# A change to a kernel

A Trainium2 kernel in Tile for eight cores. Each change is traced through the code before it is run; then its result is given, and at the end why.

## The inputs

From the reference program:

~~~python
kernel_name = 'mk_seq_preln_d1_jaxref_r4_5c19c4'
~~~

The reference program's inputs, by name, type and shape, before any split over the cores:

~~~text
L0_attn_x: bfloat16 [16, 512, 512]
L0_attn_Wq: bfloat16 [256, 512]
L0_attn_Wk: bfloat16 [256, 512]
L0_attn_Wv: bfloat16 [512, 512]
L0_attn_Wog: bfloat16 [512, 512]
L0_attn_Wig: bfloat16 [8, 512]
L0_attn_big: bfloat16 [8]
L0_attn_Wfg: bfloat16 [8, 512]
L0_attn_bfg: bfloat16 [8]
L0_attn_gamma: bfloat16 [8, 64]
L0_attn_Wout: bfloat16 [512, 512]
L0_ffn_w1: bfloat16 [2048, 512]
L0_ffn_b1: bfloat16 [2048]
L0_ffn_w2: bfloat16 [512, 2048]
L0_ffn_b2: bfloat16 [512]
~~~

## The kernel

This version passes the check below.

~~~python
from concourse import bass, mybir
from concourse.kernels.custom_comms.operand import get_peer_info
from concourse.libnrt import PhysicalAddress
from concourse.replica_groups import logical_to_physical_core_id
F32 = mybir.dt.float32
BF16 = mybir.dt.bfloat16
ALU = mybir.AluOpType
ACTF = mybir.ActivationFunctionType
AX = mybir.AxisListType
GROUPS = [list(range(8))]
ALL = ("core_a", "core_b", "hbm")
def input_shard_spec():
    return {
        "L0_attn_x": (ALL, None, None),
        "L0_ffn_w1": (ALL, None),
        "L0_ffn_w2": (None, ALL),
    }
def kernel(tc, ins, outs):
    from contextlib import ExitStack
    with ExitStack() as es:
        _body(tc, ins, outs, es)
def _body(tc, ins, outs, es):
    nc = tc.nc
    out = outs[0]
    ins = {k: v[tuple(slice(None) for _ in v.shape)] for k, v in ins.items()}
    x = ins["L0_attn_x"]
    W = {k: ins["L0_attn_" + k] for k in ("Wq", "Wk", "Wv", "Wog", "Wout", "Wig", "Wfg", "big", "bfg", "gamma")}
    w1, b1, w2, b2 = (ins["L0_ffn_" + k] for k in ("w1", "b1", "w2", "b2"))
    pid = nc.sync.partition_id()
    cst = es.enter_context(tc.sbuf_pool(name="cst", bufs=1))
    big = es.enter_context(tc.sbuf_pool(name="big", bufs=1))
    slotW = es.enter_context(tc.sbuf_pool(name="slotW", bufs=2))
    slotQ = es.enter_context(tc.sbuf_pool(name="slotQ", bufs=2))
    slotC = es.enter_context(tc.sbuf_pool(name="slotC", bufs=2))
    slotX = es.enter_context(tc.sbuf_pool(name="slotX", bufs=3))
    Dp = es.enter_context(tc.sbuf_pool(name="Dp", bufs=8))
    gpool = es.enter_context(tc.sbuf_pool(name="gpool", bufs=1))
    wrk = es.enter_context(tc.sbuf_pool(name="wrk", bufs=2))
    sml = es.enter_context(tc.sbuf_pool(name="sml", bufs=4))
    dram = es.enter_context(tc.tile_pool(name="dram", bufs=1, space=bass.MemoryType.DRAM))
    pmm = es.enter_context(tc.psum_pool(name="pmm", bufs=4))
    pH = es.enter_context(tc.psum_pool(name="pH", bufs=2))
    x_sb = [big.tile([128, 4, 512], BF16, name=f"x_sb{g}") for g in range(2)]
    wrA = slotW.tile([128, 8, 512], BF16, name="wrA", tag="W")
    wrB = slotW.tile([128, 8, 512], BF16, name="wrB", tag="W")
    wraw = {"Wq": wrA[:, 0:2], "Wk": wrA[:, 2:4], "Wv": wrA[:, 4:8], "Wog": wrB[:, 0:4], "Wout": wrB[:, 4:8]}
    wprep = slotC.tile([128, 2, 1024], BF16, name="wprep", tag="C")
    w1r = wprep[:, 0].rearrange("p (n d) -> p n d", n=2)
    w2r = wprep[:, 1].rearrange("p (n f) -> p n f", n=4)
    wg = cst.tile([16, 512], BF16, name="wg")
    gb = cst.tile([16, 1], BF16, name="gb")
    gm = cst.tile([128, 4], BF16, name="gm")
    b1s = cst.tile([128, 16], BF16, name="b1s")
    b2s = cst.tile([128, 512], BF16, name="b2s")
    def load(eng, name):
        eng.dma_start(out=wraw[name], in_=W[name].rearrange("(n p) d -> p n d", p=128))
    for g in range(2):
        for b in range(2):
            nc.sync.dma_start(out=x_sb[g][:, 2 * b:2 * b + 2, :], in_=x[b, 256 * g:256 * g + 256].rearrange("(c p) d -> p c d", p=128))
    nc.scalar.dma_start(out=wg[0:8, :], in_=W["Wig"][:, :])
    nc.scalar.dma_start(out=wg[8:16, :], in_=W["Wfg"][:, :])
    nc.scalar.dma_start(out=w1r, in_=w1.rearrange("(n p) d -> p n d", p=128))
    nc.scalar.dma_start(out=w2r, in_=w2.rearrange("(n p) f -> p n f", p=128))
    load(nc.sync, "Wq")
    load(nc.sync, "Wk")
    load(nc.sync, "Wv")
    load(nc.sync, "Wog")
    load(nc.sync, "Wout")
    nc.sync.dma_start(out=gm[:], in_=W["gamma"].flatten().rearrange("(k p) -> p k", p=128))
    nc.sync.dma_start(out=b1s[:], in_=b1.rearrange("(k p) -> p k", p=128))
    nc.sync.dma_start(out=b2s[:], in_=b2.partition_broadcast(128))
    nc.scalar.preload_act_table_set("natural_log_exp_and_others")
    ident = cst.tile([128, 128], BF16, name="ident")
    identf = cst.tile([128, 128], F32, name="identf")
    cent = cst.tile([128, 128], BF16, name="cent")
    bmask = cst.tile([128, 4, 65], BF16, name="bmask")
    hm = cst.tile([128, 4], F32, name="hm")
    selE = cst.tile([128, 2, 2, 128], BF16, name="selE")
    Rsel = cst.tile([16, 2, 8, 8], BF16, name="Rsel")
    ones = cst.tile([128, 512], F32, name="ones")
    nhalf = cst.tile([128, 8], F32, name="nhalf")
    c15 = cst.tile([128, 1], F32, name="c15")
    nc.vector.memset(ones[:], 1.0)
    nc.vector.memset(nhalf[:], -0.5)
    nc.vector.memset(c15[:], -15.0)
    ceps = cst.tile([128, 1], F32, name="ceps")
    nc.vector.memset(ceps[:], 1e-5)
    nc.gpsimd.dma_start(out=gb[0:8, :], in_=W["big"].unsqueeze(1))
    nc.gpsimd.dma_start(out=gb[8:16, :], in_=W["bfg"].unsqueeze(1))
    nc.gpsimd.affine_select(out=ident[:], in_=ones[:, 0:128], pattern=[[-1, 128]], compare_op=ALU.is_equal, fill=0.0, base=0, channel_multiplier=1)
    nc.gpsimd.affine_select(out=Rsel[:], in_=ones[0:16, 0:128].rearrange("p (a r h) -> p a r h", a=2, r=8), pattern=[[-8, 2], [0, 8], [-1, 8]], compare_op=ALU.is_equal, fill=0.0, base=0, channel_multiplier=1)
    nc.gpsimd.affine_select(out=identf[:], in_=ones[:, 0:128], pattern=[[-1, 128]], compare_op=ALU.is_equal, fill=0.0, base=0, channel_multiplier=1)
    nc.gpsimd.affine_select(out=selE[:], in_=ones[:].rearrange("p (b j d) -> p b j d", b=2, j=2), pattern=[[-64, 2], [-4, 2], [-1, 4], [0, 32]], compare_op=ALU.is_equal, fill=0.0, base=0, channel_multiplier=1)
    nc.vector.memset(cent[0:64, 0:64], -1.0 / 64)
    nc.vector.memset(cent[0:64, 64:128], 0.0)
    nc.vector.memset(cent[64:128, 0:64], 0.0)
    nc.vector.memset(cent[64:128, 64:128], -1.0 / 64)
    nc.vector.memset(bmask[:], 0.0)
    nc.vector.memset(hm[:], 0.0)
    for h in range(4):
        nc.vector.memset(bmask[32 * h:32 * h + 32, h, :], 1.0)
        nc.vector.memset(hm[32 * h:32 * h + 32, h:h + 1], 1.0)
    state = {"n": 0}
    def evac(dst, src):
        state["n"] += 1
        if state["n"] % 2:
            nc.scalar.copy(out=dst, in_=src)
        else:
            nc.vector.tensor_copy(out=dst, in_=src)
    def acopy(dst, src):
        nc.scalar.copy(out=dst, in_=src)
    def vcopy(dst, src):
        nc.vector.tensor_copy(out=dst, in_=src)
    xnT = [slotX.tile([128, 4, 512], BF16, name=f"xnT{g}", tag="X") for g in range(2)]
    def ln1(g):
        for b in range(2):
            mv = sml.tile([128, 2, 2], F32, name="mv1")
            rs = sml.tile([128, 2], F32, name="rs1")
            for e in range(2):
                st = sml.tile([128, 6], F32, name="st1")
                nc.vector.bn_stats(out=st[:], in_=x_sb[g][:, 2 * b + e, :])
                nc.vector.bn_aggr(out=mv[:, e, :], in_=st[:])
            nc.scalar.activation(out=rs[:], in_=mv[:, :, 1], func=ACTF.Ln, bias=ceps[:, 0:1])
            nc.scalar.activation(out=rs[:], in_=rs[:], func=ACTF.Exp, scale=-0.5)
            for e in range(2):
                i = 2 * b + e
                xn = wrk.tile([128, 512], BF16, name="xn")
                nc.vector.tensor_scalar(out=xn[:], in0=x_sb[g][:, i, :], scalar1=mv[:, e, 0:1], scalar2=rs[:, e:e + 1], op0=ALU.subtract, op1=ALU.mult)
                tp = pmm.tile([128, 4, 128], BF16, name="mm")
                for k in range(4):
                    nc.tensor.transpose(tp[:, k, :], xn[:, 128 * k:128 * k + 128], ident[:])
                acopy(xnT[g][:, :, 128 * i:128 * i + 128], tp[:])
    WT = {}
    for k, n in (("Wq", 2), ("Wk", 2), ("Wv", 4), ("Wog", 4)):
        WT[k] = big.tile([128, 4, 128 * n], BF16, name=k + "T")
    WoutT = big.tile([128, 4, 512], BF16, name="WoutT")
    def wtrans(name, n, rhs, dt_, cp):
        for j in range(n):
            tp = pmm.tile([128, 4, 128], dt_, name="mm")
            for k in range(4):
                blk = wraw[name][:, j, 128 * k:128 * k + 128]
                if dt_ == BF16:
                    nc.tensor.transpose(tp[:, k, :], blk, rhs[:])
                else:
                    nc.tensor.matmul(tp[:, k, :], lhsT=blk, rhs=rhs[:], start=True, stop=True)
            cp(WT[name][:, :, 128 * j:128 * j + 128], tp[:])
    ln1(0)
    gT = big.tile([128, 4, 128], BF16, name="gT")
    tp = pmm.tile([128, 4, 128], F32, name="mm")
    Rs2 = Rsel[:].rearrange("p a r h -> p (a r h)")
    for k in range(4):
        nc.tensor.matmul(tp[:, k, :], lhsT=wg[:, 128 * k:128 * k + 128], rhs=Rs2, start=True, stop=True)
    acopy(gT[:], tp[:])
    gbp = pmm.tile([128, 1], F32, name="mm")
    nc.tensor.matmul(gbp[:], lhsT=Rs2, rhs=gb[:], start=True, stop=True)
    gbf = cst.tile([128, 1], F32, name="gbf")
    nc.scalar.mul(out=gbf[:], in_=gbp[:], mul=2.0 / 15.0)
    nc.vector.tensor_tensor(out=cent[:], in0=cent[:], in1=ident[:], op=ALU.add)
    iv = identf[:].rearrange("p (b r h) -> p b r h", b=2, r=8)
    cm = cst.tile([128, 8], F32, name="cm")
    hsel = cst.tile([128, 8], F32, name="hsel")
    for b in range(2):
        nc.vector.tensor_reduce(out=cm[:, b:b + 1], in_=iv[:, b, 0:3, :], axis=AX.XY, op=ALU.add)
        nc.vector.tensor_reduce(out=cm[:, 2 + b:3 + b], in_=iv[:, b, 3:6, :], axis=AX.XY, op=ALU.add)
    mMb, mBb = (cm[:, 0:1], cm[:, 1:2]), (cm[:, 2:3], cm[:, 3:4])
    cn = cst.tile([128, 4], F32, name="cn")
    mM, mB, nM12, nM2 = (cn[:, i:i + 1] for i in range(4))
    nc.vector.tensor_tensor(out=mM, in0=mMb[0], in1=mMb[1], op=ALU.add)
    nc.vector.tensor_tensor(out=mB, in0=mBb[0], in1=mBb[1], op=ALU.add)
    iv2 = identf[:].rearrange("p (b r h) -> p r b h", b=2, r=8)
    rp = cst.tile([128, 8], F32, name="rp")
    nc.vector.tensor_reduce(out=rp[:], in_=iv2, axis=AX.XY, op=ALU.add)
    nc.vector.scalar_tensor_tensor(out=nM2, in0=rp[:, 2:3], scalar=-1.0, in1=rp[:, 5:6], op0=ALU.mult, op1=ALU.subtract)
    nc.vector.scalar_tensor_tensor(out=nM12, in0=rp[:, 1:2], scalar=-1.0, in1=rp[:, 4:5], op0=ALU.mult, op1=ALU.subtract)
    nc.vector.tensor_tensor(out=nM12, in0=nM12, in1=nM2, op=ALU.add)
    nmM = cst.tile([128, 1], F32, name="nmM")
    nc.vector.tensor_scalar(out=nmM[:], in0=mM, scalar1=-1.0, scalar2=None, op0=ALU.mult)
    nc.vector.tensor_reduce(out=hsel[:], in_=identf[:].rearrange("p (q h) -> p h q", h=8), axis=AX.X, op=ALU.add)
    NG = 512
    zb = big.tile([128, 1], F32, name="zb")
    GT = [big.tile([128, 2, 2, 2, 8], F32, name=f"GT{g}") for g in range(2)]
    e2 = slotX.tile([128, 2, NG], F32, name="e2", tag="X")
    Ebf = gpool.tile([128, NG], BF16, name="Ebf")
    Lb = [gpool.tile([128, NG], BF16, name=f"Lb{b}") for b in range(2)]
    RB = gpool.tile([128, 8, NG], BF16, name="RB")
    R = gpool.tile([128, 3, NG], F32, name="R")
    Rc = R[:].rearrange("p k (c t) -> p k c t", c=4)
    def gate_mm(g):
        gp = pmm.tile([128, 512], F32, name="mm")
        for k in range(4):
            nc.tensor.matmul(gp[:], lhsT=gT[:, k, :], rhs=xnT[g][:, k, :], start=(k == 0), stop=(k == 3))
        for b in range(2):
            for a in range(2):
                nc.scalar.activation(out=e2[64 * b:64 * b + 64, a, 256 * g:256 * g + 256], in_=gp[64 * a:64 * a + 64, 256 * b:256 * b + 256], func=ACTF.Exp, bias=gbf[64 * a:64 * a + 64, 0:1], scale=2.0 / 15.0)
    def gate_chain():
        F = Dp.tile([128, NG], F32, name="F", tag="D")
        M = Dp.tile([128, NG], F32, name="M", tag="D")
        Mc = M[:].rearrange("p (c t) -> p c t", c=4)
        bs = e2[:, 0, :]
        sp = e2[:, 1, :]
        nc.vector.tensor_scalar(out=e2[:, 1, :], in0=e2[:, 1, :], scalar1=1e18, scalar2=None, op0=ALU.min)
        nc.scalar.activation(out=sp, in_=sp, func=ACTF.Ln, bias=1.0)
        nc.vector.tensor_scalar(out=e2[:, 0, :], in0=e2[:, 0, :], scalar1=1e18, scalar2=None, op0=ALU.min)
        nc.scalar.activation(out=sp, in_=sp, func=ACTF.Exp, scale=-1.0)
        nc.scalar.activation(out=sp, in_=sp, func=ACTF.Exp, scale=30.0, bias=c15[:, 0:1])
        nc.scalar.activation(out=sp, in_=sp, func=ACTF.Ln, bias=1.0)
        nc.scalar.activation(out=bs, in_=bs, func=ACTF.Ln, bias=1.0)
        nc.scalar.activation(out=bs, in_=bs, func=ACTF.Exp, scale=-1.0)
        nc.vector.tensor_tensor_scan(out=F[:], data0=sp, data1=sp, initial=15.0, op0=ALU.add, op1=ALU.max)
        nc.vector.scalar_tensor_tensor(out=bs, in0=bs, scalar=-30.0, in1=F[:], op0=ALU.mult, op1=ALU.add)
        nc.vector.tensor_tensor_scan(out=M[:], data0=bs, data1=bs, initial=0.0, op0=ALU.max, op1=ALU.max)
        nc.gpsimd.tensor_tensor(out=Rc[:, 0], in0=bs.rearrange("p (c t) -> p c t", c=4), in1=Mc[:, :, 127:128].to_broadcast([128, 4, 128]), op=ALU.subtract)
        nc.gpsimd.tensor_tensor(out=R[:, 1, :], in0=F[:], in1=M[:], op=ALU.subtract)
        nc.gpsimd.tensor_tensor(out=Rc[:, 2, 1:4, :], in0=Mc[:, 0:3, 127:128].to_broadcast([128, 3, 128]), in1=Mc[:, 1:4, :], op=ALU.subtract)
        v = Dp.tile([128, NG], F32, name="v", tag="D")
        hb = gpool.tile([128, NG], BF16, name="hb")
        nc.vector.tensor_scalar(out=v[:], in0=M[:], scalar1=nmM[:, 0:1], scalar2=None, op0=ALU.mult)
        nc.vector.scalar_tensor_tensor(out=v[:], in0=bs, scalar=mB, in1=v[:], op0=ALU.mult, op1=ALU.add)
        vcopy(hb[:], v[:])
        nc.vector.scalar_tensor_tensor(out=v[:], in0=hb[:], scalar=nM12, in1=v[:], op0=ALU.mult, op1=ALU.add)
        vcopy(hb[:], v[:])
        nc.vector.scalar_tensor_tensor(out=v[:], in0=hb[:], scalar=nM2, in1=v[:], op0=ALU.mult, op1=ALU.add)
        vcopy(hb[:], v[:])
        for b in range(2):
            nc.vector.tensor_scalar(out=Lb[b][:], in0=hb[:], scalar1=mBb[b], scalar2=mMb[b], op0=ALU.mult, op1=ALU.add)
        rb = gpool.tile([128, NG], BF16, name="rb")
        nc.vector.tensor_scalar(out=rb[:], in0=hb[:], scalar1=mM, scalar2=mB, op0=ALU.mult, op1=ALU.add)
        for h in range(8):
            nc.vector.tensor_scalar(out=RB[:, h, :], in0=rb[:], scalar1=hsel[:, h:h + 1], scalar2=None, op0=ALU.mult)
        nc.scalar.activation(out=R[:, 0, :], in_=R[:, 0, :], func=ACTF.Exp)
        nc.scalar.activation(out=R[:, 1, :], in_=R[:, 1, :], func=ACTF.Exp, bias=c15[:, 0:1])
        nc.scalar.activation(out=Ebf[:], in_=R[:, 2, :], func=ACTF.Exp)
        nc.vector.tensor_scalar(out=zb[:], in0=Ebf[:, 0:1], scalar1=0.0, scalar2=None, op0=ALU.mult)
    def gate_T(g):
        gtp = pmm.tile([128, 2, 2, 128], F32, name="mm")
        for kd in range(2):
            for cc in range(2):
                c = 2 * g + cc
                nc.tensor.transpose(gtp[:, kd, cc, :], R[:, kd, 128 * c:128 * c + 128], identf[:])
            vcopy(GT[g][:, kd], gtp[:, kd].rearrange("p c (b r) -> p c b r", b=2)[:, :, :, 0:8])
    Dt = {}
    def decay(g, i):
        b, cc = i // 2, i % 2
        D = Dp.tile([128, 8, 128], BF16, name="D", tag="D")
        Dt[(g, i)] = D
        for j in range(2):
            dps = pmm.tile([128, 4, 128], F32, name="mm")
            nc.tensor.matmul(dps[:], lhsT=Lb[b][:, 128 * (2 * g + cc):128 * (2 * g + cc) + 128], rhs=RB[:, 4 * j:4 * j + 4, 128 * (2 * g + cc):128 * (2 * g + cc) + 128], start=True, stop=True)
            nc.scalar.activation(out=D[:, 4 * j:4 * j + 4, :], in_=dps[:], func=ACTF.Exp)
        nc.gpsimd.affine_select(out=D[:], in_=D[:], pattern=[[0, 8], [1, 128]], compare_op=ALU.is_ge, fill=0.0, base=0, channel_multiplier=-1)
    vaug = [big.tile([128, 4, 8, 65], BF16, name=f"vaug{g}") for g in range(2)]
    kT = [big.tile([128, 2, 512], BF16, name=f"kT{g}") for g in range(2)]
    qE = [big.tile([128, 2, 512], BF16, name=f"qE{g}") for g in range(2)]
    dec = [big.tile([128, 2, 4], F32, name=f"dec{g}") for g in range(2)]
    th = [big.tile([128, 4, 512], BF16, name=f"th{g}") for g in range(2)]
    Qb = [slotQ.tile([128, 2, 4, 512], BF16, name=f"Qb{g}", tag="Q") for g in range(2)]
    qT = {}
    for g in range(2):
        nc.gpsimd.memset(vaug[g][:, :, :, 64:65], 1.0)
    def proj_v(g, i):
        ps = pmm.tile([128, 512], F32, name="mm")
        for k in range(4):
            nc.tensor.matmul(ps[:], lhsT=xnT[g][:, k, 128 * i:128 * i + 128], rhs=WT["Wv"][:, k, :], start=(k == 0), stop=(k == 3))
        acopy(vaug[g][:, i, :, 0:64], ps[:].rearrange("p (h v) -> p h v", h=8))
    def proj_og(g, i):
        ps = pmm.tile([128, 512], F32, name="mm")
        for k in range(4):
            nc.tensor.matmul(ps[:], lhsT=xnT[g][:, k, 128 * i:128 * i + 128], rhs=WT["Wog"][:, k, :], start=(k == 0), stop=(k == 3))
        nc.scalar.activation(out=th[g][:, i, :], in_=ps[:], func=ACTF.Tanh, scale=0.5, bias=zb[:, 0:1])
    def proj_q(g, j):
        if j == 0:
            qT[g] = wrk.tile([128, 2, 512], BF16, name="qT", tag="x1")
        ps = pmm.tile([128, 512], F32, name="mm")
        for k in range(4):
            nc.tensor.matmul(ps[:], lhsT=WT["Wq"][:, k, 128 * j:128 * j + 128], rhs=xnT[g][:, k, :], start=(k == 0), stop=(k == 3))
        nc.scalar.mul(out=qT[g][:, j, :], in_=ps[:], mul=32.0 ** -0.5)
        for h in range(4):
            nc.vector.tensor_scalar(out=Qb[g][:, j, h, :], in0=qT[g][:, j, :], scalar1=hm[:, h:h + 1], scalar2=None, op0=ALU.mult)
    def proj_k(g, j):
        ps = pmm.tile([128, 512], F32, name="mm")
        for k in range(4):
            nc.tensor.matmul(ps[:], lhsT=WT["Wk"][:, k, 128 * j:128 * j + 128], rhs=xnT[g][:, k, :], start=(k == 0), stop=(k == 3))
        evac(kT[g][:, j, :], ps[:])
    def mk_qE(g, j):
        ps = pmm.tile([128, 2, 2, 128], F32, name="mm")
        for b in range(2):
            nc.tensor.matmul(ps[:, b], lhsT=selE[:, b, j, :], rhs=Ebf[:, 256 * g:256 * g + 256], start=True, stop=True)
        nc.vector.tensor_copy(out=dec[g][:, j, :].rearrange("p (b c) -> p b c", b=2), in_=ps[:, :, :, 127])
        nc.vector.tensor_tensor(out=qE[g][:, j, :], in0=qT[g][:, j, :], in1=ps[:].rearrange("p b c t -> p (b c t)"), op=ALU.mult)
    nc.vector.memset(Rc[:, 2, 0, :], 0.0)
    ln1(1)
    gate_mm(0)
    gate_mm(1)
    gate_chain()
    sa = sml.tile([128, 2], F32, name="sa")
    wmine = slotC.tile([128, 2048], BF16, name="wmine", tag="C")
    for i in range(2):
        nc.scalar.activation(out=wmine[:, 1024 * i:1024 * i + 1024], in_=wprep[:, i], func=ACTF.Abs, accum_out=sa[:, i:i + 1])
    sps = pmm.tile([128, 2], F32, name="mm")
    nc.tensor.matmul(sps[0:2, :], lhsT=ones[:, 0:2], rhs=sa[:], start=True, stop=True)
    smine = cst.tile([2, 2], F32, name="smine")
    sall = cst.tile([2, 8, 2], F32, name="sall")
    vcopy(smine[:], sps[0:2, :])
    with tc.collective(replica_groups=GROUPS, shared_outs=[sall[:]], sems=1) as cc:
        inc = cc.remote_dma_broadcast_einops(sall[:], smine[:], remote_sem=cc.sems[0], repeat="R p f -> S p R f")
        cc.wait_inc(cc.sems[0], inc, acquire=[sall[:]])
    thp = pmm.tile([128, 8, 2], F32, name="mm")
    nc.tensor.matmul(thp[:].rearrange("p r f -> p (r f)"), lhsT=ones[0:1, 0:128], rhs=sall[0:1].rearrange("p r f -> p (r f)"), start=True, stop=True)
    thr = cst.tile([128, 2], F32, name="thr")
    nthr = cst.tile([128, 2], F32, name="nthr")
    nc.vector.tensor_reduce(out=thr[:], in_=thp[:].rearrange("p r f -> p f r"), axis=AX.X, op=ALU.add)
    nc.vector.tensor_scalar(out=thr[:], in0=thr[:], scalar1=1.0 / (2048 * 512), scalar2=0.7, op0=ALU.mult, op1=ALU.mult)
    nc.vector.tensor_scalar(out=nthr[:], in0=thr[:], scalar1=-1.0, scalar2=None, op0=ALU.mult)
    wtrans("Wq", 2, ident, BF16, acopy)
    wtrans("Wk", 2, ident, BF16, vcopy)
    for j in range(2):
        proj_q(0, j)
        proj_k(0, j)
    wtrans("Wv", 4, cent, F32, evac)
    for i in range(4):
        proj_v(0, i)
    gate_T(0)
    decay(0, 0)
    decay(0, 2)
    wall = big.tile([128, 8, 2048], BF16, name="wall")
    for i in range(2):
        f = wprep[:, i]
        neg = wmine[:, 1024 * i:1024 * i + 1024]
        nc.vector.tensor_scalar(out=neg, in0=f, scalar1=nthr[:, i:i + 1], scalar2=None, op0=ALU.is_le)
        nc.vector.scalar_tensor_tensor(out=f, in0=f, scalar=thr[:, i:i + 1], in1=neg, op0=ALU.is_ge, op1=ALU.subtract)
        for t in range(2):
            tp = pmm.tile([128, 4, 128], BF16, name="mm")
            if i == 0:
                for k in range(4):
                    nc.tensor.transpose(tp[:, k, :], f[:, 512 * t + 128 * k:512 * t + 128 * k + 128], ident[:])
                acopy(wmine[:, 0:1024].rearrange("p (k f) -> p k f", k=4)[:, :, 128 * t:128 * t + 128], tp[:])
            else:
                for d in range(4):
                    nc.tensor.transpose(tp[:, d, :], f[:, 256 * d + 128 * t:256 * d + 128 * t + 128], ident[:])
                acopy(wmine[:, 1024 + 512 * t:1024 + 512 * t + 512].rearrange("p (k f) -> p k f", k=4), tp[:])
    with tc.collective(replica_groups=GROUPS, shared_outs=[wall[:]], sems=1) as cc:
        inc = cc.remote_dma_broadcast_einops(wall[:], wmine[:], remote_sem=cc.sems[0], repeat="R p f -> S p R f")
        cc.wait_inc(cc.sems[0], inc, acquire=[wall[:]])
    for j in range(2):
        mk_qE(0, j)
    decay(0, 1)
    decay(0, 3)
    gate_T(1)
    wtrans("Wog", 4, ident, BF16, evac)
    for i in range(4):
        proj_og(0, i)
    gmf = cst.tile([128, 4], F32, name="gmf")
    nc.vector.tensor_scalar(out=gmf[:], in0=gm[:], scalar1=0.5, scalar2=None, op0=ALU.mult)
    b1f = cst.tile([128, 16], F32, name="b1f")
    vcopy(b1f[:], b1s[:])
    for vk in range(4):
        tp = pmm.tile([128, 4, 128], BF16, name="mm")
        for j in range(4):
            nc.tensor.transpose(tp[:, j, :], wraw["Wout"][:, j, 128 * vk:128 * vk + 128], ident[:])
        nc.vector.tensor_scalar(out=WoutT[:, vk, :], in0=tp[:].rearrange("p j d -> p (j d)"), scalar1=gmf[:, vk:vk + 1], scalar2=None, op0=ALU.mult)
    xn2T = [slotX.tile([128, 4, 512], BF16, name=f"xn2T{g}", tag="X") for g in range(2)]
    Cs = [None, None]
    def unit(g, i):
        b, cc = i // 2, i % 2
        c = 2 * g + cc
        t0 = 128 * i
        D = Dt[(g, i)]
        S = pH.tile([128, 8, 128], F32, name="hp")
        P = wrk.tile([128, 8, 128], BF16, name="P")
        for j in range(2):
            nc.tensor.matmul(S[:, 4 * j:4 * j + 4, :], lhsT=kT[g][:, j, t0:t0 + 128], rhs=Qb[g][:, j, :, t0:t0 + 128], start=True, stop=True)
        if c < 3:
            kp = pmm.tile([128, 2, 128], BF16, name="mm")
            for j in range(2):
                nc.tensor.transpose(kp[:, j, :], kT[g][:, j, t0:t0 + 128], ident[:])
            kw = wrk.tile([128, 8, 32], BF16, name="kw")
            nc.vector.tensor_tensor(out=kw[:], in0=kp[:].rearrange("p j (h q) -> p (j h) q", h=4), in1=GT[g][:, 0, cc, b, :].unsqueeze(2).to_broadcast([128, 8, 32]), op=ALU.mult)
        nc.vector.tensor_tensor(out=P[:], in0=D[:], in1=S[:], op=ALU.mult)
        yield
        hp = pH.tile([128, 2, 512], F32, name="hp")
        for j in range(2):
            if c > 0:
                nc.tensor.matmul(hp[:, j, 0:260], lhsT=qE[g][:, j, t0:t0 + 128], rhs=Cs[b][1][:, j].rearrange("p h v -> p (h v)"), start=True, stop=False, skip_group_check=True)
            for h in range(4):
                nc.tensor.matmul(hp[:, j, 65 * h:65 * h + 65], lhsT=P[:, 4 * j + h, :], rhs=vaug[g][:, i, 4 * j + h, :], start=(c == 0), stop=(c == 0 or h == 3), skip_group_check=True)
        if c < 3:
            Cf = Cs[b][0] if c else big.tile([128, 2, 4, 65], F32, name=f"Cf{b}")
            Cb = wrk.tile([128, 2, 4, 65], BF16, name=f"Cb{b}")
            for j in range(2):
                kv = pmm.tile([128, 4, 65], F32, name="mm")
                nc.tensor.matmul(kv[:], lhsT=kw[:, 4 * j:4 * j + 4, :].rearrange("p h q -> p (h q)"), rhs=vaug[g][:, i, 4 * j:4 * j + 4, :].rearrange("p h v -> p (h v)"), start=True, stop=True)
                if c == 0:
                    vcopy(Cf[:, j], kv[:])
                else:
                    nc.vector.scalar_tensor_tensor(out=Cf[:, j], in0=Cf[:, j], scalar=dec[g][:, j, i:i + 1], in1=kv[:], op0=ALU.mult, op1=ALU.add)
                nc.gpsimd.tensor_tensor(out=Cb[:, j], in0=Cf[:, j], in1=bmask[:], op=ALU.mult)
            Cs[b] = (Cf, Cb)
        hv = hp[:, :, 0:260].rearrange("p j (h v) -> p j h v", h=4)
        sq = wrk.tile([128, 8, 64], BF16, name="sq")
        nc.scalar.activation(out=sq[:].rearrange("p (j h) v -> p j h v", j=2), in_=hv[:, :, :, 0:64], func=ACTF.Square)
        den = sml.tile([128, 8], F32, name="den")
        dn2 = sml.tile([128, 8], F32, name="dn2")
        ssq = sml.tile([128, 8], F32, name="ssq")
        rs = sml.tile([128, 8], F32, name="rsh")
        denj = den[:].rearrange("p (j h) -> p j h", j=2)
        nc.vector.scalar_tensor_tensor(out=denj, in0=hv[:, :, :, 64], scalar=-1.0, in1=GT[g][:, 1, cc, b, :].rearrange("p (j h) -> p j h", j=2), op0=ALU.mult, op1=ALU.max)
        nc.vector.tensor_tensor(out=denj, in0=hv[:, :, :, 64], in1=denj, op=ALU.max)
        nc.vector.tensor_scalar(out=den[:], in0=den[:], scalar1=1e-6, scalar2=1e-3, op0=ALU.add, op1=ALU.mult)
        nc.vector.tensor_tensor(out=dn2[:], in0=den[:], in1=den[:], op=ALU.mult)
        nc.vector.tensor_reduce(out=ssq[:], in_=sq[:], axis=AX.X, op=ALU.add)
        nc.vector.scalar_tensor_tensor(out=ssq[:], in0=ssq[:], scalar=1.0 / 64, in1=dn2[:], op0=ALU.mult, op1=ALU.add)
        nc.gpsimd.tensor_tensor(out=rs[:], in0=ssq[:], in1=nhalf[:], op=ALU.pow)
        gt = wrk.tile([128, 8, 64], BF16, name="gt")
        nc.vector.scalar_tensor_tensor(out=gt[:], in0=th[g][:, i, :].rearrange("p (h v) -> p h v", h=8), scalar=1.0, in1=rs[:].unsqueeze(2).to_broadcast([128, 8, 64]), op0=ALU.add, op1=ALU.mult)
        ho = wrk.tile([128, 512], BF16, name="ho")
        nc.vector.tensor_tensor(out=ho[:].rearrange("p (j h v) -> p j h v", j=2, h=4), in0=hv[:, :, :, 0:64], in1=gt[:].rearrange("p (j h) v -> p j h v", j=2), op=ALU.mult)
        yield
        hT = wrk.tile([128, 4, 128], BF16, name="hT")
        tp = pmm.tile([128, 4, 128], BF16, name="mm")
        for k in range(4):
            nc.tensor.transpose(tp[:, k, :], ho[:, 128 * k:128 * k + 128], ident[:])
        acopy(hT[:], tp[:])
        yield
        y = pmm.tile([128, 512], F32, name="mm")
        for k in range(4):
            nc.tensor.matmul(y[:], lhsT=hT[:, k, :], rhs=WoutT[:, k, :], start=(k == 0), stop=(k == 3))
        x1 = wrk.tile([128, 512], F32, name="x1", tag="x1")
        nc.vector.tensor_tensor(out=x1[:], in0=y[:], in1=x_sb[g][:, i, :], op=ALU.add)
        st = sml.tile([128, 6], F32, name="st2")
        mv = sml.tile([128, 2], F32, name="mv2")
        ve = sml.tile([128, 1], F32, name="ve2")
        rs = sml.tile([128, 1], F32, name="rs2")
        nc.vector.bn_stats(out=st[:], in_=x1[:])
        nc.vector.bn_aggr(out=mv[:], in_=st[:])
        nc.gpsimd.tensor_scalar(out=ve[:], in0=mv[:, 1:2], scalar1=1e-5, scalar2=None, op0=ALU.add)
        nc.gpsimd.tensor_tensor(out=rs[:], in0=ve[:], in1=nhalf[:, 0:1], op=ALU.pow)
        nmr = sml.tile([128, 1], F32, name="nmr")
        nc.vector.scalar_tensor_tensor(out=nmr[:], in0=mv[:, 0:1], scalar=-1.0, in1=rs[:], op0=ALU.mult, op1=ALU.mult)
        xn = wrk.tile([128, 512], BF16, name="xn")
        nc.scalar.activation(out=xn[:], in_=x1[:], func=ACTF.Identity, scale=rs[:, 0:1], bias=nmr[:, 0:1])
        nc.gpsimd.tensor_tensor(out=x_sb[g][:, i, :], in0=x1[:], in1=b2s[:], op=ALU.add)
        yield
        tp = pmm.tile([128, 4, 128], BF16, name="mm")
        for k in range(4):
            nc.tensor.transpose(tp[:, k, :], xn[:, 128 * k:128 * k + 128], ident[:])
        acopy(xn2T[g][:, :, 128 * i:128 * i + 128], tp[:])
        yield
    order = [(0, 0), (0, 2), (0, 1), (0, 3), (1, 0), (1, 2), (1, 1), (1, 3)]
    units = [unit(*u) for u in order]
    def L(fn, *a):
        return lambda: fn(*a)
    def period(n, fill):
        cur = units[n] if n < 8 else iter(())
        prv = units[n - 1] if n else iter(())
        f1, f2, f3 = fill
        def run(fs):
            for f in fs:
                f()
        next(cur, None)
        next(prv, None)
        run(f1)
        next(prv, None)
        next(cur, None)
        run(f2)
        next(prv, None)
        run(f3)
    period(0, ([], [L(proj_q, 1, 0)], [L(proj_k, 1, 0)]))
    period(1, ([L(proj_q, 1, 1)], [L(proj_k, 1, 1)], [L(mk_qE, 1, 0), L(mk_qE, 1, 1)]))
    period(2, ([L(proj_v, 1, 0)], [L(proj_v, 1, 1), L(decay, 1, 0)], [L(proj_v, 1, 2), L(decay, 1, 2)]))
    period(3, ([L(proj_v, 1, 3)], [L(decay, 1, 1)], [L(proj_og, 1, 0), L(decay, 1, 3)]))
    o_all = dram.tile([8, 8, 128, 512], BF16, name="o_all")
    with tc.collective(replica_groups=GROUPS, shared_outs=[o_all[:]], sems=8) as cc:
        hid = {}
        om = {}
        def ffn1(g, ft):
            if ft == 0:
                pool, tg = ((slotW, "W"), (slotQ, "Q"))[g]
                hid[g] = [pool.tile([128, 8, 512], BF16, name=f"hid{g}{a}", tag=tg) for a in range(2)]
                om[g] = slotC.tile([128, 4, 512], BF16, name=f"om{g}", tag="C")
            ps = pmm.tile([128, 512], F32, name="mm")
            for k in range(4):
                o0 = k * 256 + (ft % 2) * 128
                nc.tensor.matmul(ps[:], lhsT=wall[:, ft // 2, o0:o0 + 128], rhs=xn2T[g][:, k, :], start=(k == 0), stop=(k == 3))
            nc.scalar.activation(out=hid[g][ft // 8][:, ft % 8, :], in_=ps[:], func=ACTF.Gelu, bias=b1f[:, ft:ft + 1])
        acc = {}
        def ffn2(g, i, part=None):
            T = g * 4 + i
            b, c = i // 2, 2 * g + i % 2
            if not part:
                acc[T] = pmm.tile([128, 512], F32, name="mm")
            ps = acc[T]
            for ft in (range(16) if part is None else range(8 * part, 8 * part + 8)):
                o0 = 1024 + (ft % 2) * 512
                nc.tensor.matmul(ps[:], lhsT=hid[g][ft // 8][:, ft % 8, 128 * i:128 * i + 128], rhs=wall[:, ft // 2, o0:o0 + 512], start=(ft == 0), stop=(ft == 15))
            if part == 0:
                return
            nc.vector.tensor_tensor(out=om[g][:, i, :], in0=ps[:], in1=x_sb[g][:, i, :], op=ALU.add)
        period(4, ([L(proj_og, 1, 2)], [L(proj_og, 1, 1)], [L(proj_og, 1, 3)]))
        F1 = [L(ffn1, 0, ft) for ft in range(16)]
        F2 = [L(ffn2, 0, i, p) for i in range(4) for p in range(2)]
        period(5, (F1[0:2], F1[2:5], F1[5:7]))
        period(6, (F1[7:9], F1[9:12], F1[12:14]))
        period(7, (F1[14:16], F2[0:2], F2[2:3]))
        period(8, (F2[3:4], F2[4:5], F2[5:8]))
        for ft in range(16):
            ffn1(1, ft)
        for i in range(4):
            ffn2(1, i)
        outr = out.rearrange("(r b) (c p) d -> b c r p d", b=2, p=128)
        for arm in tc.SwitchCoreId([mybir.EngineType.Pool], n=128):
            rank = arm.logical % 8
            if rank == 0:
                cc.wait_entry_barrier(synchronizes=[o_all[:]])
                for T in range(8):
                    cc.wait_inc(cc.sems[T], 7 * 8, acquire=[o_all[T]])
            else:
                peer = get_peer_info(arm.pa, PhysicalAddress.from_phys(logical_to_physical_core_id(arm.logical - rank), node_id=arm.node_id_4))
                engines, full = 0, peer.peer_dma_mask
                while engines.bit_count() < 8:
                    low = full & -full
                    engines, full = engines | low, full ^ low
                for T in range(8):
                    cc.remote_dma(o_all[T, rank], om[T // 4][:, T % 4, :], remote_sem=cc.sems[T], pid=peer.peer_pid, routing_id=peer.peer_routing_id, dma_engine_mask=engines)
        with tc.If(pid == 0):
            for T in range(8):
                g, i = T // 4, T % 4
                b, c = i // 2, 2 * g + i % 2
                nc.sync.dma_start(out=outr[b, c, 0], in_=om[g][:, i, :])
                nc.sync.dma_start(out=outr[b, c, 1:8], in_=o_all[T, 1:8])
~~~

## The check

Each version is built for the chip and then run in the instruction-level simulator with its race detector on. The run must end, and the outputs must be finite and agree with the reference within bounds. A version can fail by a data race, a semaphore race, a deadlock, NaN or inf, wrong values, a read of memory that it has not written, or a refusal by the build. The simulator fills memory that was never written with NaN and refuses most reads of bytes that still belong to an earlier tile. Tile gives a tile its slot at its first write; tiles of one tag take their slots in the order in which the code first writes them, while other ready work may be reordered; a deadlock over slots is found when the kernel is built.

## Change 1, to the kernel above

~~~diff
--- before.py
+++ after.py
@@ -129,7 +129,8 @@
                 tp = pmm.tile([128, 4, 128], BF16, name="mm")
                 for k in range(4):
                     nc.tensor.transpose(tp[:, k, :], xn[:, 128 * k:128 * k + 128], ident[:])
-                acopy(xnT[g][:, :, 128 * i:128 * i + 128], tp[:])
+                last = nc.scalar.copy(out=xnT[g][:, :, 128 * i:128 * i + 128], in_=tp[:])
+        return last.ins
     WT = {}
     for k, n in (("Wq", 2), ("Wk", 2), ("Wv", 4), ("Wog", 4)):
         WT[k] = big.tile([128, 4, 128 * n], BF16, name=k + "T")
@@ -176,67 +177,69 @@
     nmM = cst.tile([128, 1], F32, name="nmM")
     nc.vector.tensor_scalar(out=nmM[:], in0=mM, scalar1=-1.0, scalar2=None, op0=ALU.mult)
     nc.vector.tensor_reduce(out=hsel[:], in_=identf[:].rearrange("p (q h) -> p h q", h=8), axis=AX.X, op=ALU.add)
-    NG = 512
     zb = big.tile([128, 1], F32, name="zb")
     GT = [big.tile([128, 2, 2, 2, 8], F32, name=f"GT{g}") for g in range(2)]
-    e2 = slotX.tile([128, 2, NG], F32, name="e2", tag="X")
-    Ebf = gpool.tile([128, NG], BF16, name="Ebf")
-    Lb = [gpool.tile([128, NG], BF16, name=f"Lb{b}") for b in range(2)]
-    RB = gpool.tile([128, 8, NG], BF16, name="RB")
-    R = gpool.tile([128, 3, NG], F32, name="R")
-    Rc = R[:].rearrange("p k (c t) -> p k c t", c=4)
+    e2g = slotX.tile([128, 2, 2, 256], F32, name="e2", tag="X")
+    Ff = Dp.tile([128, 512], F32, name="Ff", tag="D")
+    Mf = Dp.tile([128, 512], F32, name="Mf", tag="D")
+    Mc = Mf[:].rearrange("p (c t) -> p c t", c=4)
+    vv = Dp.tile([128, 2, 256], F32, name="vv", tag="D")
+    Ebf = gpool.tile([128, 512], BF16, name="Ebf")
+    Lb = [gpool.tile([128, 512], BF16, name=f"Lb{b}") for b in range(2)]
+    RB = gpool.tile([128, 8, 512], BF16, name="RB")
+    R = gpool.tile([128, 2, 3, 256], F32, name="R")
+    hbs = gpool.tile([128, 2, 256], BF16, name="hbs")
+    rbs = gpool.tile([128, 2, 256], BF16, name="rbs")
+    nc.vector.memset(R[:, 0, 2, 0:128], 0.0)
     def gate_mm(g):
         gp = pmm.tile([128, 512], F32, name="mm")
         for k in range(4):
             nc.tensor.matmul(gp[:], lhsT=gT[:, k, :], rhs=xnT[g][:, k, :], start=(k == 0), stop=(k == 3))
-        for b in range(2):
-            for a in range(2):
-                nc.scalar.activation(out=e2[64 * b:64 * b + 64, a, 256 * g:256 * g + 256], in_=gp[64 * a:64 * a + 64, 256 * b:256 * b + 256], func=ACTF.Exp, bias=gbf[64 * a:64 * a + 64, 0:1], scale=2.0 / 15.0)
-    def gate_chain():
-        F = Dp.tile([128, NG], F32, name="F", tag="D")
-        M = Dp.tile([128, NG], F32, name="M", tag="D")
-        Mc = M[:].rearrange("p (c t) -> p c t", c=4)
-        bs = e2[:, 0, :]
-        sp = e2[:, 1, :]
-        nc.vector.tensor_scalar(out=e2[:, 1, :], in0=e2[:, 1, :], scalar1=1e18, scalar2=None, op0=ALU.min)
-        nc.scalar.activation(out=sp, in_=sp, func=ACTF.Ln, bias=1.0)
-        nc.vector.tensor_scalar(out=e2[:, 0, :], in0=e2[:, 0, :], scalar1=1e18, scalar2=None, op0=ALU.min)
-        nc.scalar.activation(out=sp, in_=sp, func=ACTF.Exp, scale=-1.0)
+        for a in (1, 0):
+            for b in range(2):
+                nc.scalar.activation(out=e2g[64 * b:64 * b + 64, g, a, :], in_=gp[64 * a:64 * a + 64, 256 * b:256 * b + 256], func=ACTF.Exp, bias=gbf[64 * a:64 * a + 64, 0:1], scale=2.0 / 15.0)
+    def gate_chain(g):
+        cs = slice(256 * g, 256 * g + 256)
+        F, M, v, hb, rb = Ff[:, cs], Mf[:, cs], vv[:, g, :], hbs[:, g, :], rbs[:, g, :]
+        Rg = R[:, g]
+        Rc = Rg.rearrange("p k (c t) -> p k c t", c=2)
+        bs, sp = e2g[:, g, 0, :], e2g[:, g, 1, :]
+        nc.vector.tensor_scalar(out=e2g[:, g], in0=e2g[:, g], scalar1=1e18, scalar2=None, op0=ALU.min)
+        nc.scalar.activation(out=e2g[:, g], in_=e2g[:, g], func=ACTF.Ln, bias=1.0)
+        nc.scalar.activation(out=e2g[:, g], in_=e2g[:, g], func=ACTF.Exp, scale=-1.0)
         nc.scalar.activation(out=sp, in_=sp, func=ACTF.Exp, scale=30.0, bias=c15[:, 0:1])
         nc.scalar.activation(out=sp, in_=sp, func=ACTF.Ln, bias=1.0)
-        nc.scalar.activation(out=bs, in_=bs, func=ACTF.Ln, bias=1.0)
-        nc.scalar.activation(out=bs, in_=bs, func=ACTF.Exp, scale=-1.0)
-        nc.vector.tensor_tensor_scan(out=F[:], data0=sp, data1=sp, initial=15.0, op0=ALU.add, op1=ALU.max)
-        nc.vector.scalar_tensor_tensor(out=bs, in0=bs, scalar=-30.0, in1=F[:], op0=ALU.mult, op1=ALU.add)
-        nc.vector.tensor_tensor_scan(out=M[:], data0=bs, data1=bs, initial=0.0, op0=ALU.max, op1=ALU.max)
-        nc.gpsimd.tensor_tensor(out=Rc[:, 0], in0=bs.rearrange("p (c t) -> p c t", c=4), in1=Mc[:, :, 127:128].to_broadcast([128, 4, 128]), op=ALU.subtract)
-        nc.gpsimd.tensor_tensor(out=R[:, 1, :], in0=F[:], in1=M[:], op=ALU.subtract)
-        nc.gpsimd.tensor_tensor(out=Rc[:, 2, 1:4, :], in0=Mc[:, 0:3, 127:128].to_broadcast([128, 3, 128]), in1=Mc[:, 1:4, :], op=ALU.subtract)
-        v = Dp.tile([128, NG], F32, name="v", tag="D")
-        hb = gpool.tile([128, NG], BF16, name="hb")
-        nc.vector.tensor_scalar(out=v[:], in0=M[:], scalar1=nmM[:, 0:1], scalar2=None, op0=ALU.mult)
-        nc.vector.scalar_tensor_tensor(out=v[:], in0=bs, scalar=mB, in1=v[:], op0=ALU.mult, op1=ALU.add)
-        vcopy(hb[:], v[:])
-        nc.vector.scalar_tensor_tensor(out=v[:], in0=hb[:], scalar=nM12, in1=v[:], op0=ALU.mult, op1=ALU.add)
-        vcopy(hb[:], v[:])
-        nc.vector.scalar_tensor_tensor(out=v[:], in0=hb[:], scalar=nM2, in1=v[:], op0=ALU.mult, op1=ALU.add)
-        vcopy(hb[:], v[:])
+        nc.vector.tensor_tensor_scan(out=F, data0=sp, data1=sp, initial=(15.0 if g == 0 else Ff[:, 255:256]), op0=ALU.add, op1=ALU.max)
+        nc.vector.scalar_tensor_tensor(out=bs, in0=bs, scalar=-30.0, in1=F, op0=ALU.mult, op1=ALU.add)
+        nc.vector.tensor_tensor_scan(out=M, data0=bs, data1=bs, initial=(0.0 if g == 0 else Mf[:, 255:256]), op0=ALU.max, op1=ALU.max)
+        nc.vector.tensor_scalar(out=v, in0=M, scalar1=nmM[:, 0:1], scalar2=None, op0=ALU.mult)
+        nc.vector.scalar_tensor_tensor(out=v, in0=bs, scalar=mB, in1=v, op0=ALU.mult, op1=ALU.add)
+        vcopy(hb, v)
+        nc.vector.scalar_tensor_tensor(out=v, in0=hb, scalar=nM12, in1=v, op0=ALU.mult, op1=ALU.add)
+        vcopy(hb, v)
+        nc.vector.scalar_tensor_tensor(out=v, in0=hb, scalar=nM2, in1=v, op0=ALU.mult, op1=ALU.add)
+        vcopy(hb, v)
+        nc.vector.tensor_scalar(out=rb, in0=hb, scalar1=mM, scalar2=mB, op0=ALU.mult, op1=ALU.add)
         for b in range(2):
-            nc.vector.tensor_scalar(out=Lb[b][:], in0=hb[:], scalar1=mBb[b], scalar2=mMb[b], op0=ALU.mult, op1=ALU.add)
-        rb = gpool.tile([128, NG], BF16, name="rb")
-        nc.vector.tensor_scalar(out=rb[:], in0=hb[:], scalar1=mM, scalar2=mB, op0=ALU.mult, op1=ALU.add)
+            nc.vector.tensor_scalar(out=Lb[b][:, cs], in0=hb, scalar1=mBb[b], scalar2=mMb[b], op0=ALU.mult, op1=ALU.add)
         for h in range(8):
-            nc.vector.tensor_scalar(out=RB[:, h, :], in0=rb[:], scalar1=hsel[:, h:h + 1], scalar2=None, op0=ALU.mult)
-        nc.scalar.activation(out=R[:, 0, :], in_=R[:, 0, :], func=ACTF.Exp)
-        nc.scalar.activation(out=R[:, 1, :], in_=R[:, 1, :], func=ACTF.Exp, bias=c15[:, 0:1])
-        nc.scalar.activation(out=Ebf[:], in_=R[:, 2, :], func=ACTF.Exp)
-        nc.vector.tensor_scalar(out=zb[:], in0=Ebf[:, 0:1], scalar1=0.0, scalar2=None, op0=ALU.mult)
+            nc.vector.tensor_scalar(out=RB[:, h, cs], in0=rb, scalar1=hsel[:, h:h + 1], scalar2=None, op0=ALU.mult)
+        nc.gpsimd.tensor_tensor(out=Rc[:, 0], in0=bs.rearrange("p (c t) -> p c t", c=2), in1=Mc[:, 2 * g:2 * g + 2, 127:128].to_broadcast([128, 2, 128]), op=ALU.subtract)
+        nc.gpsimd.tensor_tensor(out=Rg[:, 1, :], in0=F, in1=M, op=ALU.subtract)
+        if g == 0:
+            nc.gpsimd.tensor_tensor(out=Rc[:, 2, 1, :], in0=Mf[:, 127:128].to_broadcast([128, 128]), in1=Mf[:, 128:256], op=ALU.subtract)
+        else:
+            nc.gpsimd.tensor_tensor(out=Rc[:, 2], in0=Mc[:, 1:3, 127:128].to_broadcast([128, 2, 128]), in1=Mc[:, 2:4, :], op=ALU.subtract)
+        nc.scalar.activation(out=Rg[:, 0, :], in_=Rg[:, 0, :], func=ACTF.Exp)
+        nc.scalar.activation(out=Rg[:, 1, :], in_=Rg[:, 1, :], func=ACTF.Exp, bias=c15[:, 0:1])
+        nc.scalar.activation(out=Ebf[:, cs], in_=Rg[:, 2, :], func=ACTF.Exp)
+        if g:
+            nc.vector.tensor_scalar(out=zb[:], in0=Ebf[:, 511:512], scalar1=0.0, scalar2=None, op0=ALU.mult)
     def gate_T(g):
         gtp = pmm.tile([128, 2, 2, 128], F32, name="mm")
         for kd in range(2):
             for cc in range(2):
-                c = 2 * g + cc
-                nc.tensor.transpose(gtp[:, kd, cc, :], R[:, kd, 128 * c:128 * c + 128], identf[:])
+                nc.tensor.transpose(gtp[:, kd, cc, :], R[:, g, kd, 128 * cc:128 * cc + 128], identf[:])
             vcopy(GT[g][:, kd], gtp[:, kd].rearrange("p c (b r) -> p c b r", b=2)[:, :, :, 0:8])
     Dt = {}
     def decay(g, i):
@@ -287,15 +290,21 @@
             nc.tensor.matmul(ps[:, b], lhsT=selE[:, b, j, :], rhs=Ebf[:, 256 * g:256 * g + 256], start=True, stop=True)
         nc.vector.tensor_copy(out=dec[g][:, j, :].rearrange("p (b c) -> p b c", b=2), in_=ps[:, :, :, 127])
         nc.vector.tensor_tensor(out=qE[g][:, j, :], in0=qT[g][:, j, :], in1=ps[:].rearrange("p b c t -> p (b c t)"), op=ALU.mult)
-    nc.vector.memset(Rc[:, 2, 0, :], 0.0)
-    ln1(1)
     gate_mm(0)
+    gate_chain(0)
+    last_x = ln1(1)
     gate_mm(1)
-    gate_chain()
-    sa = sml.tile([128, 2], F32, name="sa")
-    wmine = slotC.tile([128, 2048], BF16, name="wmine", tag="C")
-    for i in range(2):
-        nc.scalar.activation(out=wmine[:, 1024 * i:1024 * i + 1024], in_=wprep[:, i], func=ACTF.Abs, accum_out=sa[:, i:i + 1])
+    wtrans("Wq", 2, ident, BF16, acopy)
+    wtrans("Wk", 2, ident, BF16, vcopy)
+    gate_chain(1)
+    for j in range(2):
+        proj_q(0, j)
+        proj_k(0, j)
+    with tc.issue_after(last_x):
+        sa = sml.tile([128, 2], F32, name="sa")
+        wmine = slotC.tile([128, 2048], BF16, name="wmine", tag="C")
+        for i in range(2):
+            nc.scalar.activation(out=wmine[:, 1024 * i:1024 * i + 1024], in_=wprep[:, i], func=ACTF.Abs, accum_out=sa[:, i:i + 1])
     sps = pmm.tile([128, 2], F32, name="mm")
     nc.tensor.matmul(sps[0:2, :], lhsT=ones[:, 0:2], rhs=sa[:], start=True, stop=True)
     smine = cst.tile([2, 2], F32, name="smine")
@@ -304,60 +313,49 @@
     with tc.collective(replica_groups=GROUPS, shared_outs=[sall[:]], sems=1) as cc:
         inc = cc.remote_dma_broadcast_einops(sall[:], smine[:], remote_sem=cc.sems[0], repeat="R p f -> S p R f")
         cc.wait_inc(cc.sems[0], inc, acquire=[sall[:]])
-    thp = pmm.tile([128, 8, 2], F32, name="mm")
-    nc.tensor.matmul(thp[:].rearrange("p r f -> p (r f)"), lhsT=ones[0:1, 0:128], rhs=sall[0:1].rearrange("p r f -> p (r f)"), start=True, stop=True)
-    thr = cst.tile([128, 2], F32, name="thr")
-    nthr = cst.tile([128, 2], F32, name="nthr")
-    nc.vector.tensor_reduce(out=thr[:], in_=thp[:].rearrange("p r f -> p f r"), axis=AX.X, op=ALU.add)
-    nc.vector.tensor_scalar(out=thr[:], in0=thr[:], scalar1=1.0 / (2048 * 512), scalar2=0.7, op0=ALU.mult, op1=ALU.mult)
-    nc.vector.tensor_scalar(out=nthr[:], in0=thr[:], scalar1=-1.0, scalar2=None, op0=ALU.mult)
-    wtrans("Wq", 2, ident, BF16, acopy)
-    wtrans("Wk", 2, ident, BF16, vcopy)
-    for j in range(2):
-        proj_q(0, j)
-        proj_k(0, j)
     wtrans("Wv", 4, cent, F32, evac)
-    for i in range(4):
-        proj_v(0, i)
+    proj_v(0, 0)
+    proj_v(0, 2)
     gate_T(0)
     decay(0, 0)
     decay(0, 2)
     wall = big.tile([128, 8, 2048], BF16, name="wall")
-    for i in range(2):
-        f = wprep[:, i]
-        neg = wmine[:, 1024 * i:1024 * i + 1024]
-        nc.vector.tensor_scalar(out=neg, in0=f, scalar1=nthr[:, i:i + 1], scalar2=None, op0=ALU.is_le)
-        nc.vector.scalar_tensor_tensor(out=f, in0=f, scalar=thr[:, i:i + 1], in1=neg, op0=ALU.is_ge, op1=ALU.subtract)
-        for t in range(2):
-            tp = pmm.tile([128, 4, 128], BF16, name="mm")
-            if i == 0:
-                for k in range(4):
-                    nc.tensor.transpose(tp[:, k, :], f[:, 512 * t + 128 * k:512 * t + 128 * k + 128], ident[:])
-                acopy(wmine[:, 0:1024].rearrange("p (k f) -> p k f", k=4)[:, :, 128 * t:128 * t + 128], tp[:])
-            else:
-                for d in range(4):
-                    nc.tensor.transpose(tp[:, d, :], f[:, 256 * d + 128 * t:256 * d + 128 * t + 128], ident[:])
-                acopy(wmine[:, 1024 + 512 * t:1024 + 512 * t + 512].rearrange("p (k f) -> p k f", k=4), tp[:])
-    with tc.collective(replica_groups=GROUPS, shared_outs=[wall[:]], sems=1) as cc:
-        inc = cc.remote_dma_broadcast_einops(wall[:], wmine[:], remote_sem=cc.sems[0], repeat="R p f -> S p R f")
-        cc.wait_inc(cc.sems[0], inc, acquire=[wall[:]])
-    for j in range(2):
-        mk_qE(0, j)
-    decay(0, 1)
-    decay(0, 3)
-    gate_T(1)
-    wtrans("Wog", 4, ident, BF16, evac)
-    for i in range(4):
-        proj_og(0, i)
+    def quantise():
+        thp = pmm.tile([128, 8, 2], F32, name="mm")
+        nc.tensor.matmul(thp[:].rearrange("p r f -> p (r f)"), lhsT=ones[0:1, 0:128], rhs=sall[0:1].rearrange("p r f -> p (r f)"), start=True, stop=True)
+        thr = cst.tile([128, 2], F32, name="thr")
+        nthr = cst.tile([128, 2], F32, name="nthr")
+        nc.vector.tensor_reduce(out=thr[:], in_=thp[:].rearrange("p r f -> p f r"), axis=AX.X, op=ALU.add)
+        nc.vector.tensor_scalar(out=thr[:], in0=thr[:], scalar1=1.0 / (2048 * 512), scalar2=0.7, op0=ALU.mult, op1=ALU.mult)
+        nc.vector.tensor_scalar(out=nthr[:], in0=thr[:], scalar1=-1.0, scalar2=None, op0=ALU.mult)
+        for i in range(2):
+            f = wprep[:, i]
+            neg = wmine[:, 1024 * i:1024 * i + 1024]
+            nc.vector.tensor_scalar(out=neg, in0=f, scalar1=nthr[:, i:i + 1], scalar2=None, op0=ALU.is_le)
+            nc.vector.scalar_tensor_tensor(out=f, in0=f, scalar=thr[:, i:i + 1], in1=neg, op0=ALU.is_ge, op1=ALU.subtract)
+            for t in range(2):
+                tp = pmm.tile([128, 4, 128], BF16, name="mm")
+                if i == 0:
+                    for k in range(4):
+                        nc.tensor.transpose(tp[:, k, :], f[:, 512 * t + 128 * k:512 * t + 128 * k + 128], ident[:])
+                    acopy(wmine[:, 0:1024].rearrange("p (k f) -> p k f", k=4)[:, :, 128 * t:128 * t + 128], tp[:])
+                else:
+                    for d in range(4):
+                        nc.tensor.transpose(tp[:, d, :], f[:, 256 * d + 128 * t:256 * d + 128 * t + 128], ident[:])
+                    acopy(wmine[:, 1024 + 512 * t:1024 + 512 * t + 512].rearrange("p (k f) -> p k f", k=4), tp[:])
+        with tc.collective(replica_groups=GROUPS, shared_outs=[wall[:]], sems=1) as cc:
+            inc = cc.remote_dma_broadcast_einops(wall[:], wmine[:], remote_sem=cc.sems[0], repeat="R p f -> S p R f")
+            cc.wait_inc(cc.sems[0], inc, acquire=[wall[:]])
     gmf = cst.tile([128, 4], F32, name="gmf")
     nc.vector.tensor_scalar(out=gmf[:], in0=gm[:], scalar1=0.5, scalar2=None, op0=ALU.mult)
     b1f = cst.tile([128, 16], F32, name="b1f")
     vcopy(b1f[:], b1s[:])
-    for vk in range(4):
-        tp = pmm.tile([128, 4, 128], BF16, name="mm")
-        for j in range(4):
-            nc.tensor.transpose(tp[:, j, :], wraw["Wout"][:, j, 128 * vk:128 * vk + 128], ident[:])
-        nc.vector.tensor_scalar(out=WoutT[:, vk, :], in0=tp[:].rearrange("p j d -> p (j d)"), scalar1=gmf[:, vk:vk + 1], scalar2=None, op0=ALU.mult)
+    def wout_T():
+        for vk in range(4):
+            tp = pmm.tile([128, 4, 128], BF16, name="mm")
+            for j in range(4):
+                nc.tensor.transpose(tp[:, j, :], wraw["Wout"][:, j, 128 * vk:128 * vk + 128], ident[:])
+            nc.vector.tensor_scalar(out=WoutT[:, vk, :], in0=tp[:].rearrange("p j d -> p (j d)"), scalar1=gmf[:, vk:vk + 1], scalar2=None, op0=ALU.mult)
     xn2T = [slotX.tile([128, 4, 512], BF16, name=f"xn2T{g}", tag="X") for g in range(2)]
     Cs = [None, None]
     def unit(g, i):
@@ -464,10 +462,12 @@
         run(f2)
         next(prv, None)
         run(f3)
-    period(0, ([], [L(proj_q, 1, 0)], [L(proj_k, 1, 0)]))
-    period(1, ([L(proj_q, 1, 1)], [L(proj_k, 1, 1)], [L(mk_qE, 1, 0), L(mk_qE, 1, 1)]))
-    period(2, ([L(proj_v, 1, 0)], [L(proj_v, 1, 1), L(decay, 1, 0)], [L(proj_v, 1, 2), L(decay, 1, 2)]))
-    period(3, ([L(proj_v, 1, 3)], [L(decay, 1, 1)], [L(proj_og, 1, 0), L(decay, 1, 3)]))
+    def wog_T():
+        wtrans("Wog", 4, ident, BF16, evac)
+    period(0, ([L(proj_v, 0, 1), L(proj_v, 0, 3)], [L(wog_T), L(proj_og, 0, 0)], [L(proj_og, 0, 2), L(decay, 0, 1), L(decay, 0, 3), L(mk_qE, 0, 0), L(mk_qE, 0, 1)]))
+    period(1, ([L(quantise), L(wout_T)], [L(proj_og, 0, 1)], [L(proj_og, 0, 3), L(gate_T, 1)]))
+    period(2, ([L(proj_q, 1, 0)], [L(proj_k, 1, 0), L(proj_q, 1, 1)], [L(proj_k, 1, 1), L(decay, 1, 0)]))
+    period(3, ([L(proj_v, 1, 0), L(decay, 1, 2)], [L(proj_v, 1, 2), L(mk_qE, 1, 0)], [L(proj_v, 1, 1), L(mk_qE, 1, 1), L(decay, 1, 1), L(decay, 1, 3)]))
     o_all = dram.tile([8, 8, 128, 512], BF16, name="o_all")
     with tc.collective(replica_groups=GROUPS, shared_outs=[o_all[:]], sems=8) as cc:
         hid = {}
@@ -495,7 +495,7 @@
             if part == 0:
                 return
             nc.vector.tensor_tensor(out=om[g][:, i, :], in0=ps[:], in1=x_sb[g][:, i, :], op=ALU.add)
-        period(4, ([L(proj_og, 1, 2)], [L(proj_og, 1, 1)], [L(proj_og, 1, 3)]))
+        period(4, ([L(proj_og, 1, 0)], [L(proj_v, 1, 3), L(proj_og, 1, 2)], [L(proj_og, 1, 1), L(proj_og, 1, 3)]))
         F1 = [L(ffn1, 0, ft) for ft in range(16)]
         F2 = [L(ffn2, 0, i, p) for i in range(4) for p in range(2)]
         period(5, (F1[0:2], F1[2:5], F1[5:7]))
~~~

### Trace

1. Hunks in order.
 - `ln1` keeps its last ScalarE copy and returns `last.ins`.
 - The gate block is reshaped: `e2g` [128,2,2,256] (tag "X"); `Ff`, `Mf`, `vv` (tag "D") now span both halves; `R` is [128,2,3,256]; `hbs`, `rbs` are added; `gate_chain(g)` runs per half; `gate_T` reads `R[:, g, kd, ...]`.
 - The order becomes `gate_mm(0)`, `gate_chain(0)`, `ln1(1)`, `gate_mm(1)`, Wq/Wk transposes, `gate_chain(1)`, q/k projections; the Abs pass sits under `tc.issue_after(last_x)`.
 - Threshold, ternary pass and the `wall` broadcast become `quantise()`; Wout's transpose becomes `wout_T()`; Wog's becomes `wog_T()`. `proj_v(0,1)`, `proj_v(0,3)`, every `proj_og(0,i)`, `mk_qE(0,j)`, `decay(0,1)`, `decay(0,3)` and `gate_T(1)` move into the period fills.
 - Periods 0 to 4 get new fill lists.

2. Is the split scan right? For g=0 F starts at 15.0 and covers columns 0..255. For g=1 the start is `Ff[:, 255:256]`, the last column that half 0 wrote, as a [128,1] fp32 operand in SBUF at partition 0, like the other operands. M continues likewise from `Mf[:, 255:256]`. `gate_chain(0)` is traced before `gate_chain(1)`, so the carried columns are written first and the recurrence is unchanged.

3. Are all bytes of `R` written? Plane 0 and plane 1 are written whole for each g. Plane 2 for g=0: columns 0..127 come from `nc.vector.memset(R[:, 0, 2, 0:128], 0.0)`, columns 128..255 from `Mf[:, 127:128]` minus `Mf[:, 128:256]`. Plane 2 for g=1: `Mc[:, 1:3, 127:128]` minus `Mc[:, 2:4, :]`, chunks 2 and 3 against the ends of 1 and 2. This equals the old chunk formula. The GpSimd operations touch SBUF only.

4. Does `e2g` get every partition before the min? In `gate_mm(g)` the four Exp calls cover a=1,0 and b=0,1, so partitions 0..63 and 64..127 of both planes of half g. `gate_chain(g)` follows `gate_mm(g)` for each g. Closed by those loops.

5. Tag "X" has 3 slots. First writes: `xnT0`, `e2`, `xnT1`, then `xn2T0` in stage 5 of unit (0,0), in period 1. `proj_og(0,3)` still reads `xnT0` after that point, in period 1's third fill. `e2` has had its last read in `gate_chain(1)`, well before, so a slot is free. `xn2T1` first appears in period 5, after the last reads of `xnT0`. There is no cycle if any released slot serves the next tile.

6. Tag "D" has 8 slots. `Ff`, `Mf`, `vv` plus the decays (0,0), (0,2), (0,1), (0,3), (1,0) make 8. The ninth decay waits for the three gate tiles, whose last readers are in `gate_chain(1)`, all traced before any decay. Tag "x1" (2 slots): `qT[0]` is last read by `mk_qE(0,1)` in period 0, before the first `x1` in period 1; `qT[1]` then keeps one slot through period 3 while the `x1` tiles pass through the other.

7. The fills now produce operands of the units, so each read in a unit is set against its producer. `period` is not altered and runs: `next(cur)`; `next(prv)`; `run(f1)`; `next(prv)`; `next(cur)`; `run(f2)`; `next(prv)`; `run(f3)`. A unit's stages end at its yields: stage 1 ends after `P`, stage 2 after `ho`, stage 3 after `hT`, stage 4 after `x_sb`, stage 5 after `xn2T`. Stages 1 and 2 therefore run in the unit's own period, and stage 2 runs after f1 but before f2.

8. Period 0, by hand, with cur = unit (0,0) and prv empty. Stage 1 reads `kT[0]`, `Qb[0]`, `Dt[(0,0)]`, `GT[0]`: all made before. f1: `proj_v(0,1)`, `proj_v(0,3)`. Stage 2 reads `vaug[0][:, 0]` (made by `proj_v(0,0)`), and then `nc.vector.scalar_tensor_tensor(out=gt[:], in0=th[g][:, i, :]...)` with g=0, i=0. Who has written `th[0][:, 0, :]`? The only writer is `nc.scalar.activation(out=th[g][:, i, :], in_=ps[:], func=ACTF.Tanh, ...)` in `proj_og`. The old block `for i in range(4): proj_og(0, i)` ahead of the units is removed. The new call is `L(proj_og, 0, 0)` in f2 of period 0, which `run(f2)` calls after the second `next(cur)`. The read is traced before the write.

9. Could the generator delay the `gt` line past f2? Python runs everything between the first and second `yield` in the second `next(cur)`, and `gt` and `ho` both stand before the second `yield`. Could scheduling restore the order? Tile derives dependencies from the order of accesses as traced, so a write traced later is a write-after-read that must follow the read. `th[0]` has no earlier writer of any sort: it is a `big` tile without memset. The suspicion stands: the read of 512 columns on 128 partitions meets bytes that nothing has written.

10. The same test for the other units. Unit (0,2) runs stage 2 in period 1; `proj_og(0,2)` is in period 0's f3: earlier. Unit (0,1), period 2: `proj_og(0,1)` in period 1's f2. Unit (0,3), period 3: period 1's f3. Unit (1,0), period 4: `proj_og(1,0)` is in period 4's f1, ahead of stage 2. Units (1,2), (1,1) and (1,3) have theirs in period 4. Only the first unit is short.

11. Other moved producers. `mk_qE(0,j)` in period 0's f3 precedes the first c=1 unit in period 2. `wout_T` in period 1's f1 precedes `y` of unit (0,0), stage 4 in period 1. `gate_T(1)` in period 1 precedes unit (1,0). `proj_v(1,0)` comes in period 3, `proj_v(1,3)` in period 4 f2, before unit (1,3) in period 7. `decay(1,0)` is in period 2. `quantise` in period 1 fills `wall` before `ffn1` in period 5. These close.

12. How is the fault met? `th[0]` first occurs as a read. The simulator's memory never written is NaN, and the check names a read of unwritten memory as a failure of its own. If the value passed through, NaN would enter `gt`, `ho` and the output. A tile gets its slot at its first write, so the builder might instead object to, or be unable to order, a read ahead of that write; the printed lines do not decide this. The forecast is a failure on every schedule, by reading `th[0][:, 0, :]` before `proj_og(0, 0)` writes it.

Verdict before the run: it reads memory that it has not written, or goes out of bounds (chance of passing: 3 in 100).

### Result

The version read memory that it had not written, or went out of bounds.

~~~text
concourse.bass_interp.WorkerFailure: Worker process crashed during simulation: 1 (exit code 1), 2 (exit code 1), 3 (exit code 1), 4 (exit code 1), 5 (exit code 1), 6 (exit code 1), 7 (exit code 1), 8 (exit code 1)
Worker 1 raised RuntimeError: Attempt to read data for sbuf tensor th0_307 (id: 75) accessed memory that's uninitialized
(The other workers' errors are in this exception's `raised`, and on stderr.)
~~~

## Trying a fix

Steps 8 and 9 found this: the uninitialised `th0_307` (id 75), reported by worker 1, is `th[0]`, read for `gt` before period 0's f2 calls `proj_og(0, 0)`. That call can move to f1, behind `wog_T`, which makes its weights; other units already hold by step 10.

~~~diff
--- before.py
+++ after.py
@@ -465,5 +465,5 @@
     def wog_T():
         wtrans("Wog", 4, ident, BF16, evac)
-    period(0, ([L(proj_v, 0, 1), L(proj_v, 0, 3)], [L(wog_T), L(proj_og, 0, 0)], [L(proj_og, 0, 2), L(decay, 0, 1), L(decay, 0, 3), L(mk_qE, 0, 0), L(mk_qE, 0, 1)]))
+    period(0, ([L(proj_v, 0, 1), L(proj_v, 0, 3), L(wog_T), L(proj_og, 0, 0)], [], [L(proj_og, 0, 2), L(decay, 0, 1), L(decay, 0, 3), L(mk_qE, 0, 0), L(mk_qE, 0, 1)]))
     period(1, ([L(quantise), L(wout_T)], [L(proj_og, 0, 1)], [L(proj_og, 0, 3), L(gate_T, 1)]))
     period(2, ([L(proj_q, 1, 0)], [L(proj_k, 1, 0), L(proj_q, 1, 1)], [L(proj_k, 1, 1), L(decay, 1, 0)]))
~~~

`run(f1)` precedes the second `next(cur)`, so the Wog transposes and the Tanh write of `th[0][:, 0, :]` now come before `gt`. `zb` and `xnT[0]` are already written. No tile is added, and the four "mm" slots are released by each evacuation. The remaining risk is a race or numerical fault in the split gate chain or moved collective that the crash hid; the traced producers and slot counts make that less likely. Chance of passing: 88 in 100.

The patched version passed the check.

The run confirms that `wog_T` and `proj_og(0, 0)` in f1 put the Tanh write ahead of `gt`, and no further fault showed; the patched version was not run on a chip. The patch cures the fault. It gives up the place of the Wog transposes and that projection behind stage 2 of unit (0,0), and f2 of period 0 is left empty. Both calls could also stand just before `period(0, ...)`.

## Why change 1 failed

The deciding rule comes from the code and from Tile's tracking of access history: a write traced after a read is ordered behind it, so it cannot supply the value. Before the change, the loop `for i in range(4): proj_og(0, i)` ahead of all units protected these lines.

A chip would be harmed: `gt` takes whatever SBUF held instead of the tanh, and `ho` is wrong for that unit.

The trace in hindsight. The forecast of a failure was right, and by the right cause: steps 8 and 9 decided it.

Step 6 is false in "The ninth decay waits for the three gate tiles": there are eight decays. The ninth tile of tag "D" is the sixth decay, (1,2), and it needs one released slot. The conclusion of that step is unaffected.

Step 12 left open whether the builder would object to a read ahead of the tile's first write. The result settles it: the program was built, and the simulator refused the read as uninitialized. The finding of step 10, that only the first unit is short, fits the patched version, which moves no other unit's `proj_og` call and passed.

To carry over. When producers move from before a generator-driven pipeline into its fill lists, set each read of every stage, the one before the first yield included, against the exact fill that writes it, starting with the first unit: a fill run after the `next` that reads comes too late.
